# A change to a kernel

A Trainium2 kernel in raw Bass. Each change is traced through the code before it is run; then its result is given, and at the end why.

## The inputs

From the reference program:

~~~python
kernel_name = 'mk_recurrent_d2_jaxref_r8_99eb28'
~~~

The reference program's inputs, by name, type and shape:

~~~text
L0_attn_x: float32 [1, 2048, 128]
L0_attn_w_qkv: float32 [128, 384]
L0_attn_w_out: float32 [128, 128]
L0_attn_b_out: float32 [128]
L0_attn_gamma: float32 [128]
L0_attn_beta: float32 [128]
L0_ffn_attention_mask: float32 [4, 1, 512, 512]
L0_ffn_position_ids: int32 [4, 512]
L0_ffn_router_w: float32 [128, 1]
L0_ffn_router_b: float32 [1]
L0_ffn_wq: float32 [128, 128]
L0_ffn_wk: float32 [128, 128]
L0_ffn_wv: float32 [128, 128]
L0_ffn_wo: float32 [128, 128]
L0_ffn_w1: float32 [128, 512]
L0_ffn_w2: float32 [512, 128]
L0_ffn_ln1: float32 [128]
L0_ffn_ln2: float32 [128]
L1_attn_W_Q: float32 [16, 128, 64]
L1_attn_W_K: float32 [16, 128, 64]
L1_attn_W_V: float32 [16, 128, 64]
L1_attn_W_O: float32 [16, 64, 128]
L1_attn_b_Q: float32 [16, 64]
L1_attn_b_K: float32 [16, 64]
L1_attn_b_V: float32 [16, 64]
L1_attn_b_O: float32 [128]
L1_ffn_w_gate: int32 [384, 128]
L1_ffn_w_up: int32 [384, 128]
L1_ffn_w_down: int32 [128, 384]
~~~

## The kernel

This version passes the check below. Parts that the changes do not touch are left out, as marked.

~~~python
from contextlib import ExitStack
import math
import numpy as np
import concourse.bass as bass
from concourse import mybir
F32 = mybir.dt.float32
F32R = mybir.dt.float32r
BF16 = mybir.dt.bfloat16
I32 = mybir.dt.int32
ALU = mybir.AluOpType
ACT = mybir.ActivationFunctionType
AX_X = mybir.AxisListType.X
P = 128
S = 2048
D = 128
T = S // P
C = 512
NC = S // C
TC = C // P
H = 16
# ... lines 21 to 23 left out
GH = 4
# ... lines 25 to 28 left out
SEL = S // 8 - 1
SLOTS = SEL + 1
NS = SLOTS // P
# ... lines 32 to 40 left out
NEG = -1e30
# ... lines 42 to 44 left out
        self.engine, self.semaphore, self.steps = engine, semaphore, 0
# ... lines 46 to 59 left out
        def sb(name, shape, dt=F32):
            return ctx.enter_context(nc.sbuf_tensor(name, shape, dt))
        def sem(name):
            return ctx.enter_context(nc.semaphore(name))
# ... lines 64 to 89 left out
        v_projected = sem("v_projected")
# ... lines 91 to 94 left out
        bank = sh.bank
# ... lines 96 to 191 left out
def attention0(nc, a, sh):
    with ExitStack() as ctx:
        def sb(name, shape, dt=F32):
            return ctx.enter_context(nc.sbuf_tensor(name, shape, dt))
        def sem(name):
            return ctx.enter_context(nc.semaphore(name))
        VW = 32
        WR = 4
        NB = 2
# ... lines 201 to 215 left out
        weighted = sem("weighted")
# ... lines 217 to 220 left out
        bank = sh.bank
        score_bank = bank[0:GH]
        out_bank = bank[4]
# ... lines 224 to 227 left out
        def _(sp):
            for group in range(G):
# ... lines 230 to 232 left out
                heads = slice(group * GH * HD0, (group + 1) * GH * HD0)
# ... lines 234 to 243 left out
        def _(pool):
# ... lines 245 to 252 left out
            for group in range(G):
                if group >= NB:
                    pool.wait_ge(weighted, WR + (group - NB + 1) * NC * T)
                heads = sh.v0[:, :, group * GH * HD0:(group + 1) * GH * HD0]
# ... lines 257 to 259 left out
        def _(pe):
            def scores(par, done, kt, qc):
                for h in range(GH):
                    if h in ACT_HEADS:
                        pe.wait_ge(act_relu, (done + kt) * len(ACT_HEADS) + ACT_HEADS.index(h) + 1)
                    else:
                        pe.wait_ge(dve_relu, (done + kt) * len(DVE_HEADS) + DVE_HEADS.index(h) + 1)
# ... lines 267 to 269 left out
            def weigh(par, done, kt):
                pe.wait_ge(act_relu, (done + kt + 2) * len(ACT_HEADS))
                pe.wait_ge(dve_relu, (done + kt + 2) * len(DVE_HEADS))
                for h in range(GH):
                    last = nc.tensor.matmul(out_bank[h * VW:(h + 1) * VW, :], v_cols[par][:, kt, h, :],
                                            w[:, kt % WR, h, :], start=(kt == 0), stop=(kt == T - 1))
                last.then_inc(weighted, 1)
            with pe.Fori(0, G // NB) as pair:
                for par in range(NB):
                    with pe.Fori(0, NC) as qc:
                        pe.wait_ge(rows_loaded[par], (pair + 1) * (16 * LOADS))
                        pe.wait_ge(v_copied, pair * NB + (par + 1))
                        turn = pe.snap(pair * (NB * NC) + (par * NC) + qc)
                        done = pe.snap(turn * T)
                        scores(par, done, 0, qc)
                        for kt in range(1, T):
                            scores(par, done, kt, qc)
                            if kt == 1:
                                pe.wait_ge(out_copied, turn + 1)
                            weigh(par, done, kt - 1)
                        weigh(par, done, T - 1)
                        pe.wait_ge(out_copied, turn + 2)
                        pe.wait_ge(out_done, turn + 1)
# ... lines 293 to 297 left out
        def _(act):
            with act.Fori(0, G * NC) as turn:
                for kt in range(T):
                    act.wait_ge(weighted, turn * T + (kt + 1))
                    for h in ACT_HEADS:
                        act.wait_ge(scored, turn * (T * GH) + (kt * GH + h + 1))
                        nc.scalar.activation(w[:, kt % WR, h, :], score_bank[h], ACT.Relu).then_inc(act_relu, 1)
        @block.vector
        def _(dve):
            with dve.Fori(0, G) as group:
                with dve.Fori(0, NC) as qc:
                    turn = dve.snap(group * NC + qc)
                    for kt in range(T):
                        dve.wait_ge(weighted, turn * T + (kt + 1))
                        for h in DVE_HEADS:
                            dve.wait_ge(scored, turn * (T * GH) + (kt * GH + h + 1))
                            nc.vector.tensor_scalar(w[:, kt % WR, h, :], score_bank[h], 0.0, None, ALU.max)\
                                .then_inc(dve_relu, 1)
                    dve.wait_ge(weighted, turn * T + (WR + T))
                    nc.vector.tensor_copy(o_sb[:, :], out_bank).then_inc(out_copied, 1)
                    dve.wait_ge(out_turned, turn + 1)
                    nc.vector.tensor_scalar(den[:, :, :], turn_view[:, :, :, HD0], KERN_EPS * math.sqrt(HD0), None,
                                            ALU.add).then_inc(den_step, 1)
                    dve.wait_ge(den_step, turn * 2 + 1)
                    nc.vector.reciprocal(den[:, :, :], den[:, :, :]).then_inc(den_step, 1)
                    dve.wait_ge(den_step, turn * 2 + 2)
# ... lines 324 to 327 left out
def routed0(nc, a, sh):
    with ExitStack() as ctx:
        def sb(name, shape, dt=F32):
            return ctx.enter_context(nc.sbuf_tensor(name, shape, dt))
        def sem(name):
            return ctx.enter_context(nc.semaphore(name))
# ... lines 334 to 353 left out
        diag = sb("diag", [P, T, P])
# ... lines 355 to 378 left out
        prob = sb("prob", [P, H, NS, SEL])
        probT = sb("probT", [P, 4, NS, SLOTS])
        top = sb("top", [P, H, NS])
# ... lines 382 to 393 left out
        consts_set = sem("consts_set")
# ... lines 395 to 423 left out
        weighted = sem("weighted_sel")
# ... lines 425 to 439 left out
        bank = sh.bank
# ... lines 441 to 445 left out
        def _(sp):
# ... lines 447 to 460 left out
        def _(pool):
# ... lines 462 to 467 left out
            link(nc.gpsimd.affine_select(out=lower[:, :], in_=lower[:, :], compare_op=ALU.is_gt, fill=0.0,
                                         base=0, pattern=[[-1, P]], channel_multiplier=1))
            link(nc.gpsimd.memset(head_rows[:, :], 1.0 / math.sqrt(HD0)))
            link(nc.gpsimd.affine_select(out=head_rows[:, :], in_=head_rows[:, :], compare_op=ALU.is_ge, fill=0.0,
                                         base=0, pattern=[[-HD0, H]], channel_multiplier=1))
            nc.gpsimd.affine_select(out=head_rows[:, :], in_=head_rows[:, :], compare_op=ALU.is_ge, fill=0.0,
                                    base=HD0 - 1, pattern=[[HD0, H]], channel_multiplier=-1)\
                .then_inc(consts_set, 1)
        @block.vector
        def _(dve):
            link = Chain(dve, step)
            dve.wait_ge(router_loaded, 64)
            for t in range(T):
                last = nc.vector.tensor_tensor_reduce(out=diag[:, t, :], in0=sh.xa[:, t, 0:D], in1=router_b[:, :],
                                                      scale=1.0, scalar=0.0, op0=ALU.mult, op1=ALU.add,
# ... lines 483 to 492 left out
            dve.wait_ge(consts_set, 1)
# ... lines 494 to 536 left out
            def rms_norm(n, src, turn_bank):
                for s in range(NS):
                    last = nc.vector.tensor_tensor_reduce(out=hn[:, s, :], in0=src[:, s, 0:D], in1=src[:, s, 0:D],
                                                          scale=1.0, scalar=0.0, op0=ALU.mult, op1=ALU.add,
# ... lines 541 to 572 left out
            def mask_scores(h):
# ... lines 574 to 580 left out
                nc.vector.tensor_scalar(top[:, h, :], top[:, h, :], -1.0, None, ALU.mult).then_inc(masked, 1)
            def take_probs(h):
                dve.wait_ge(prob_turned, h + 1)
                if h >= 4:
                    dve.wait_ge(weighted, h - 3)
# ... lines 586 to 593 left out
            dve.wait_ge(weighted, H)
# ... lines 595 to 630 left out
            for c in range(NC):
                at = slice(c * TC, (c + 1) * TC)
# ... lines 633 to 637 left out
        def _(act):
            for n in range(NS * NC):
                s, c = n // NC, n % NC
                act.wait_ge(placed, n + 1)
                nc.scalar.copy(onehotT[:, s, c * C:(c + 1) * C], bank[c]).then_inc(placed_out, 1)
# ... lines 643 to 662 left out
            nc.scalar.activation(gate[:, 1, :], gate[:, 0, :], ACT.Exp, scale=-GELU_C).then_inc(gate_exp, 1)
            for c in range(NC):
                act.wait_ge(combined, c + 1)
                nc.scalar.activation(sig[:, c * TC:(c + 1) * TC, :], sig[:, c * TC:(c + 1) * TC, :], ACT.Exp,
                                     scale=-1.0).then_inc(sig_exp, 1)
        @block.tensor
        def _(pe):
# ... lines 670 to 699 left out
            def rows(r):
# ... lines 701 to 732 left out
            def score(h):
                pe.wait_ge(qkT_done, h + 1)
                if h >= 2:
                    pe.wait_ge(masked, h - 1)
                for s in range(NS):
                    last = nc.tensor.matmul(bank[h % 2][:, s * SLOTS:s * SLOTS + SEL], qT[:, h, s * P:(s + 1) * P],
                                            kT[:, 0:SEL], start=True, stop=True)
                last.then_inc(scored, 1)
# ... lines 741 to 749 left out
            def weigh(h):
                pe.wait_ge(probT_done, h + 1)
                for s in range(NS):
                    for k in range(NS):
                        last = nc.tensor.matmul(bank[4][:, s * D + h * HD0:s * D + (h + 1) * HD0],
                                                probT[0:SELS[k], h % 4, k, s * P:(s + 1) * P],
                                                vs[0:SELS[k], k, h * HD0:(h + 1) * HD0],
                                                start=(k == 0), stop=(k == NS - 1))
                last.then_inc(weighted, 1)
# ... lines 759 to 795 left out
def join0(nc, a, sh):
    with ExitStack() as ctx:
        def sb(name, shape, dt=F32):
            return ctx.enter_context(nc.sbuf_tensor(name, shape, dt))
        def sem(name):
            return ctx.enter_context(nc.semaphore(name))
        w_out = sb("w_out", [P, D])
        rows = sb("rows", [P, 3, D])
# ... lines 804 to 821 left out
        bank = sh.bank
        block = ctx.enter_context(nc.Block())
        @block.sync
        def _(sp):
            sp.dma_start(w_out[:, :], a["L0_attn_w_out"]).then_inc(w_loaded, 16)
            for n, name in enumerate(("b_out", "gamma", "beta")):
                sp.dma_start(rows[:, n, :], a["L0_attn_" + name].partition_broadcast(P)).then_inc(w_loaded, 16)
        @block.tensor
        def _(pe):
# ... lines 831 to 850 left out
        def _(act):
            for c in range(NC):
                act.wait_ge(turned, c + 1)
                nc.scalar.copy(oT[:, c * C:(c + 1) * C], bank[c]).then_inc(oT_done, 1)
# ... lines 855 to 857 left out
            for c in range(NC):
                act.wait_ge(xn_turned, c + 1)
                nc.scalar.copy(sh.xnT[:, c * C:(c + 1) * C], bank[c]).then_inc(xnT_done, 1)
        @block.vector
        def _(dve):
# ... lines 863 to 877 left out
            for c in range(NC):
                at = slice(c * TC, (c + 1) * TC)
# ... lines 880 to 894 left out
            for t in range(T):
                nc.vector.tensor_scalar(sh.xa[:, t, 0:D], sh.x[:, t, :], moments[:, t, 0:1], rstd[:, 1, t:t + 1],
                                        ALU.subtract, ALU.mult).then_inc(normed, 1)
def gated1(nc, a, sh):
    with ExitStack() as ctx:
        def sb(name, shape, dt=F32):
            return ctx.enter_context(nc.sbuf_tensor(name, shape, dt))
        def sem(name):
            return ctx.enter_context(nc.semaphore(name))
# ... lines 904 to 906 left out
        act_gate = sb("act_gate", [P, 2, C])
# ... lines 908 to 917 left out
        bank = sh.bank
        block = ctx.enter_context(nc.Block())
        @block.sync
        def _(sp):
            for n, name in enumerate(("w_gate", "w_up")):
# ... lines 923 to 926 left out
        def _(pe):
            for n in range(3):
                pe.wait_ge(w_scaled, n + 1)
                for f in range(F1T):
                    last = nc.tensor.transpose(bank[n][:, f * P:(f + 1) * P], w_real[:, n, f * P:(f + 1) * P],
                                               sh.ident[:, :])
                last.then_inc(w_turned, 1)
            pe.wait_ge(wT_done, 3)
            for f in range(F1T):
                for c in range(NC):
# ... lines 937 to 939 left out
                    for m in range(2):
                        last = nc.tensor.matmul(bank[2 * (n % 2) + m], wT[:, m, f * P:(f + 1) * P],
                                                sh.xnT[:, c * C:(c + 1) * C], start=True, stop=True)
# ... lines 943 to 952 left out
        def _(act):
            for n in range(3):
                act.wait_ge(w_turned, n + 1)
                nc.scalar.copy(wT[:, n, :], bank[n][:, 0:F1]).then_inc(wT_done, 1)
# ... lines 957 to 966 left out
        def _(dve):
            dve.wait_ge(w_loaded, 48)
            for n in range(3):
                nc.vector.tensor_scalar(w_real[:, n, :], w_int[:, n, :], Q_SCALE, None, ALU.mult).then_inc(w_scaled, 1)
            for n in range(F1T * NC):
                f, c = n // NC, n % NC
                dve.wait_ge(gate_act, n + 1)
                nc.vector.tensor_tensor(inner[:, f, c * C:(c + 1) * C], act_gate[:, n % 2, :], bank[2 * (n % 2) + 1],
                                        ALU.mult).then_inc(inner_done, 1)
def one(ap, n, axis):
    if isinstance(n, int):
        return ap[n] if axis == 0 else ap[:, n]
    if axis == 0:
        return ap[bass.ds(n, 1)].rearrange("o m d -> (o m) d")
    if len(ap.shape) == 3:
        return ap[:, bass.ds(n, 1), :].rearrange("p o m -> p (o m)")
    return ap[:, bass.ds(n, 1), :, :].rearrange("p o t d -> p (o t) d")
def column(bias, m, h, part):
    return bias[part, m, h:h + 1] if isinstance(h, int) else bias[part, m, bass.ds(h, 1)]
def attention1(nc, a, sh, out):
    with ExitStack() as ctx:
        def sb(name, shape, dt=F32):
            return ctx.enter_context(nc.sbuf_tensor(name, shape, dt))
# ... lines 990 to 1016 stand in the diff
        prob = sb("prob1", [P, PR, 2, C])
        acc = sb("acc", [P, 2, C])
        z = sb("z", [P, C])
        part_max = sb("part_max", [P, T, NC])
        neg_max = sb("neg_max", [P, T])
# ... lines 1022 to 1028 stand in the diff
        rows_loaded1 = sem("rows_loaded1")
        wo_loaded = sem("wo_loaded")
        qk_loaded = [sem(f"qk_loaded{n}") for n in range(2)]
        v_loaded = [sem(f"v_loaded{n}") for n in range(2)]
        consts_set = sem("consts1_set")
        pool_step = sem("pool1_step")
        bias_turned = sem("bias_turned")
        bias_done = sem("bias_done")
# ... lines 1037 to 1051 stand in the diff
        mixed = sem("mixed1")
        inv_done = sem("inv_done")
        sum_done = sem("sum_done")
# ... lines 1055 to 1098 stand in the diff
            sp.wait_ge(v_done, 2 * T)
            for h in range(2):
                load_v(h, h)
# ... lines 1102 to 1108 stand in the diff
            for c in range(NC):
                sp.wait_ge(result_done, c + 1)
                sp.dma_start(out[0].rearrange("(t p) d -> p t d", p=P)[:, c * TC:(c + 1) * TC, :],
                             attn[:, c * TC:(c + 1) * TC, :]).then_inc(stored, 16)
# ... lines 1113 to 1359 stand in the diff
                    t = qc * TC + j
                    last = nc.vector.scalar_tensor_tensor(out=attn[:, t, :], in0=mix_bank[:, j * P:(j + 1) * P],
# ... lines 1362 to 1387 stand in the diff
    "L0_ffn_wv", "L0_ffn_wo", "L0_ffn_w1", "L0_ffn_w2", "L0_ffn_ln1", "L0_ffn_ln2",
    "L1_attn_W_Q", "L1_attn_W_K", "L1_attn_W_V", "L1_attn_W_O", "L1_attn_b_Q", "L1_attn_b_K", "L1_attn_b_V",
    "L1_attn_b_O", "L1_ffn_w_gate", "L1_ffn_w_up", "L1_ffn_w_down",
]
def build(nc, a, out):
    with ExitStack() as ctx:
        sh = Shared()
        def sb(name, shape, dt=F32):
            return ctx.enter_context(nc.sbuf_tensor(name, shape, dt))
        sh.x = sb("x", [P, T, D])
        sh.xa = sb("xa", [P, T, D + 2])
        sh.xnT = sb("xnT", [P, S])
        sh.g = sb("g", [P, T, D])
        sh.ident = sb("ident", [P, P])
        sh.ones = sb("ones", [P, P])
        sh.psum = ctx.enter_context(nc.psum_tensor("psum", [P, 8, C], F32))
        sh.bank = [sh.psum[:, b, :] for b in range(8)]
        sh.parts_dram = nc.dram_tensor("parts_dram", [2, PARTS, D, S], BF16, kind="Internal").ap()
        with ExitStack() as layer0:
            sh.v0 = layer0.enter_context(nc.sbuf_tensor("v0", [P, T, D], F32))
            sh.o0 = layer0.enter_context(nc.sbuf_tensor("o0", [P, T, H, HD0], F32))
# ... lines 1409 to 1414 left out
def kernel(**inputs):
# ... lines 1416 to 1419 left out
    for name in INPUTS:
        array = np.ascontiguousarray(inputs[name])
        arrays["in_" + name] = array
        a[name] = nc.dram_tensor("in_" + name, array.shape, mybir.dt.from_np(array.dtype), kind="ExternalInput").ap()
    out = nc.dram_tensor("out", (1, S, D), F32, kind="ExternalOutput").ap()
# ... lines 1425 to 1427 left out
~~~

## The check

Each version is built for the chip and then run in the instruction-level simulator with its race detector on. The run must end, and the outputs must be finite and agree with the reference within bounds. A version can fail by a data race, a semaphore race, a deadlock, NaN or inf, wrong values, a read of memory that it has not written, or a refusal by the build. The simulator fills memory that was never written with NaN and refuses most reads of bytes that still belong to an earlier tile. The race detector takes semaphore waits and drains, with what follows from them, as order. Queue order serves between TensorE's matmuls and transposes, except in the row-tile case below; on another engine it does not order a compute instruction's write after an earlier compute instruction's read, whatever the distance. It also counts as data races, when nothing orders them, two engines on one PSUM bank and 32-partition quadrant, reads included; two matmuls from different row tiles of one tiling mode into one bank and quadrant; and two Pool instructions in which different Q7 cores both read or both write the same 16 partitions, the cores being counted from each operand's start partition. A wait on an engine's compute instruction covers its earlier compute instructions. Most reads of SBUF or PSUM bytes last written under another tensor's name are refused, padding included.

## Change 1, to the kernel above

~~~diff
--- before.py
+++ after.py
@@ -990,27 +990,55 @@
         def sem(name):
             return ctx.enter_context(nc.semaphore(name))
         W = HD1
+        TOP, LOW = slice(0, W), slice(W, 2 * W)
         PR = 4
+        LEAD = 2
         SCALE = 1.0 / math.sqrt(HD1)
         PAIRS = [(qc, j) for qc in range(NC) for j in range(2 * qc + 2)]
         NPAIR = len(PAIRS)
-        PROJ = 2 * NC
-        MAXES = [(i, c) for i in range(T) for c in range(i // TC + 1)]
-        UNITS = PROJ + len(MAXES)
-        SPREAD = NPAIR - 3
-        DIAG = 2 * NC
         BODY = 2
-        wq = [sb(f"wq{n}", [P, 2 * W]) for n in range(2)]
-        wk = [sb(f"wk{n}", [P, 2 * W]) for n in range(2)]
+        maxima = [[("maximum", (i, c)) for i in range(qc * TC, (qc + 1) * TC) for c in range(qc + 1)]
+                  for qc in range(NC)]
+        UNIT = [("project", 0), ("project", 1)] + maxima[0]
+        for qc in range(1, NC):
+            UNIT += [("project", qc + 1)] if qc + 1 < NC else []
+            UNIT += maxima[qc][:3] + [("turn", qc - 1)] + maxima[qc][3:]
+        UNIT += [("turn", NC - 1)]
+        UNITS = len(UNIT)
+        PROJECT = [UNIT.index(("project", c)) for c in range(NC)]
+        TURN = [UNIT.index(("turn", c)) for c in range(NC)]
+        GAPS = 4
+        HOLD = {"project": 6, "maximum": 2, "turn": 3}
+        SPREAD = (NPAIR - 2) * GAPS
+        slot_units = [[] for _ in range(NPAIR * GAPS)]
+        BANK, free, ready = [], [0, 0], {}
+        for u, (kind, what) in enumerate(UNIT):
+            after = {"project": 0, "maximum": ready.get(("project", what[0] // TC)) if kind == "maximum" else 0,
+                     "turn": ready.get(("chunk", what))}[kind]
+            b = 0 if free[0] <= free[1] else 1
+            slot = min(max(u * SPREAD // UNITS, free[b], after, 0), NPAIR * GAPS - 1)
+            BANK.append(b)
+            slot_units[slot].append(u)
+            free[b] = slot + HOLD[kind]
+            if kind == "project":
+                ready[kind, what] = slot + HOLD[kind]
+            elif kind == "maximum":
+                ready["chunk", what[0] // TC] = slot + HOLD[kind] + 1
+        FREES = [2 if kind == "project" else 1 for kind, _ in UNIT]
+        FREED = [sum(FREES[v] for v in range(u + 1) if BANK[v] == BANK[u]) for u in range(UNITS)]
+        BANK_FREES = [sum(FREES[u] for u in range(UNITS) if BANK[u] == b) for b in range(2)]
+        SUM_STEP = [qc * (qc + 1) + 2 * qc + 2 for qc in range(NC - 1)] + [NPAIR - 1]
+        CHUNK_END = [(qc + 1) * (qc + 2) - 1 for qc in range(NC)]
+        wkq = [sb(f"wkq{n}", [P, 2 * W]) for n in range(2)]
         wo = sb("wo", [P, H, D])
-        bias = sb("bias", [P, 2, H])
+        bias = sb("bias", [P, H])
         row_o = sb("row_o", [P, D])
         q_hi = [sb(f"q_hi{n}", [P, S], F32R) for n in range(2)]
         k_both = [sb(f"k_both{n}", [P, S], F32R) for n in range(2)]
         q_lo = [sb(f"q_lo{n}", [P, S], F32R) for n in range(2)]
         k_hi = [sb(f"k_hi{n}", [P, S], F32R) for n in range(2)]
-        k_tmp = sb("k_tmp", [P, C], F32R)
         causal = sb("causal", [P, P], BF16)
+        never = sb("never", [P, P], BF16)
         ident_b = sb("ident_b", [P, P], BF16)
         v_all = sb("v_all", [P, H, T, W])
         v_head = [sb(f"v_head{n}", [P, T, W]) for n in range(2)]
@@ -1022,7 +1050,7 @@
         inv = sb("inv", [P, TC])
         attn = sh.xa[:, :, 0:D]
         rows = prob[:, 0, :, :].rearrange("p m c -> p (m c)")
-        bias_rows = acc[0:H, 0, 0:4 * W].rearrange("h (m w) -> h m w", m=2)
+        bias_rows = acc[0:H, 0, 0:2 * W]
         wv = v_head[0][:, :, :].rearrange("p t d -> p (t d)")
         bias_loaded = sem("bias_loaded")
         wv_loaded = sem("wv_loaded")
@@ -1037,15 +1065,12 @@
         v_projected = sem("v1_projected")
         v_done = sem("v1_done")
         prep_filled = sem("prep_filled")
-        prep_freed = sem("prep_freed")
+        prep_freed = [sem(f"prep_freed{b}") for b in range(2)]
         act_split = sem("act_split")
         max_done = sem("max_done")
-        max_turned = sem("max_turned")
-        max_copied = sem("max_copied")
         part_step = sem("part_step")
         st_filled = sem("st_filled")
         exp_done = sem("exp_done")
-        diag_masked = sem("diag_masked")
         weighted = sem("weighted1")
         summed = sem("summed")
         z_copied = sem("z_copied")
@@ -1055,44 +1080,47 @@
         added = sem("added")
         result_step = sem("result_step")
         act_passed = sem("act_passed")
-        pool_passed = sem("pool_passed")
         result_done = sem("result_done")
         stored = sem("stored")
         bank = sh.bank
         st_slot = [sh.psum[:, 2 * n:2 * n + 2, :] for n in range(2)]
+        v_bank = bank[0:4]
         prep_bank = bank[4:6]
+        sum_bank = prep_bank[0]
         out_bank = bank[6]
         mix_bank = bank[7]
         block = ctx.enter_context(nc.Block())
-        def first_column(qc, j):
-            return max(0, 2 * j * P - qc * C)
-        def units_of(n):
-            return range(min(UNITS, UNITS * n // SPREAD), min(UNITS, UNITS * (n + 1) // SPREAD))
+        def first_column(qc, j, m=0):
+            return max(0, (2 * j + m) * P - qc * C)
+        def wait_freed(engine, h, u, extra=0):
+            engine.wait_ge(prep_freed[BANK[u]], h * BANK_FREES[BANK[u]] + (FREED[u] + extra))
         def heads(engine, body):
             with engine.Fori(0, H // BODY - 1) as n:
                 for p in range(BODY):
                     body(engine.snap(n * BODY + p), p, True)
             for p in range(BODY):
                 body(H - BODY + p, p, p < BODY - 1)
+        def ahead(h, p, n, more):
+            if n + LEAD < NPAIR:
+                return [(h, p, n + LEAD)]
+            return [(h + 1, 1 - p, n + LEAD - NPAIR)] if more else []
         @block.sync
         def _(sp):
-            for m, name in enumerate(("b_Q", "b_K")):
-                for n in range(2):
-                    sp.dma_start(bias_rows[:, m, n * W:(n + 1) * W], a["L1_attn_" + name]).then_inc(bias_loaded, 16)
+            for m, name in enumerate(("b_K", "b_Q")):
+                sp.dma_start(bias_rows[:, m * W:(m + 1) * W], a["L1_attn_" + name]).then_inc(bias_loaded, 16)
             sp.dma_start(wv.rearrange("m (h d) -> m h d", d=W), a["L1_attn_W_V"].rearrange("h m d -> m h d"))\
                 .then_inc(wv_loaded, 16)
+            def load_qk(h, p):
+                for n, name in enumerate(("W_K", "W_Q")):
+                    sp.dma_start(wkq[p][:, n * W:(n + 1) * W], one(a["L1_attn_" + name], h, 0))\
+                        .then_inc(qk_loaded[p], 16)
+            def load_v(h, p):
+                sp.dma_start(v_head[p][:, :, :], one(v_all, h, 1)).then_inc(v_loaded[p], 16)
+            load_qk(0, 0)
             sp.dma_start(rows[:, :], a["L1_attn_b_V"].rearrange("h d -> (h d)").partition_broadcast(P))\
                 .then_inc(rows_loaded1, 16)
             sp.dma_start(row_o[:, :], a["L1_attn_b_O"].partition_broadcast(P)).then_inc(rows_loaded1, 16)
-            def load_qk(h, p):
-                for tile, name in ((wq[p], "W_Q"), (wk[p], "W_K")):
-                    for n in range(2):
-                        sp.dma_start(tile[:, n * W:(n + 1) * W], one(a["L1_attn_" + name], h, 0))\
-                            .then_inc(qk_loaded[p], 16)
-            def load_v(h, p):
-                sp.dma_start(v_head[p][:, :, :], one(v_all, h, 1)).then_inc(v_loaded[p], 16)
-            for h in range(2):
-                load_qk(h, h)
+            load_qk(1, 1)
             for n in range(2):
                 sp.dma_start(wo[n * W:(n + 1) * W, :, :], a["L1_attn_W_O"].rearrange("h d m -> d h m"))\
                     .then_inc(wo_loaded, 16)
@@ -1102,7 +1130,7 @@
             with sp.Fori(0, H // BODY - 1) as n:
                 for p in range(BODY):
                     h = sp.snap(n * BODY + p)
-                    sp.wait_ge(prep_filled, h * UNITS + PROJ)
+                    sp.wait_ge(prep_filled, h * UNITS + (PROJECT[-1] + 1))
                     load_qk(h + 2, p)
                     sp.wait_ge(weighted, (h + 1) * NPAIR + PR)
                     load_v(h + 2, p)
@@ -1113,247 +1141,254 @@
             sp.wait_ge(stored, 16 * NC)
         @block.gpsimd
         def _(pool):
-            pool.sem_inc(prep_freed, 2)
             pool.sem_inc(exp_done, 2)
             pool.sem_inc(weighted, PR)
             pool.sem_inc(summed, PR)
             pool.sem_inc(sum_done, 2)
             pool.sem_inc(mixed, 1)
             pool.sem_inc(inv_done, 1)
+            pool.sem_inc(z_copied, 1)
             pool.sem_inc(added, 1)
             link = Chain(pool, pool_step)
             link(nc.gpsimd.memset(causal[:, :], 0.0))
             link(nc.gpsimd.affine_select(out=causal[:, :], in_=causal[:, :], compare_op=ALU.is_ge, fill=NEG,
                                          base=0, pattern=[[-1, P]], channel_multiplier=1))
+            link(nc.gpsimd.memset(never[:, :], NEG))
             link(nc.gpsimd.tensor_copy(ident_b[:, :], sh.ident[:, :]))
             for n in range(2):
-                link(nc.gpsimd.memset(k_hi[n][W:W + 1, :].bitcast(F32), 1.0))
-            nc.gpsimd.memset(part_max[:, :, :], -3.0e38).then_inc(consts_set, 1)
+                last = nc.gpsimd.memset(k_hi[n][W:W + 1, :].bitcast(F32), 1.0)
+            last.then_inc(consts_set, 1)
             def body(h, p, more):
-                diag = 0
                 for n, (qc, j) in enumerate(PAIRS):
-                    q0 = first_column(qc, j)
                     pool.wait_ge(exp_done, h * NPAIR + (n + 3))
                     pair = prob[:, n % PR, :, :]
-                    if j >= 2 * qc:
-                        pool.sem_inc(pool_passed, 1)
-                        wide = pair[:, :, q0:q0 + 2 * P]
-                        nc.gpsimd.affine_select(out=wide, in_=wide, compare_op=ALU.is_ge, fill=0.0, base=0,
-                                                pattern=[[-P, 2], [1, 2 * P]], channel_multiplier=-1)\
-                            .then_inc(diag_masked, 1)
-                        diag += 1
-                        pool.wait_ge(diag_masked, h * DIAG + diag)
                     sums = acc[:, qc % 2, :]
                     if j == 0:
                         pool.wait_ge(sum_done, h * NC + (qc + 1))
                         nc.gpsimd.tensor_tensor(sums, pair[:, 0, :], pair[:, 1, :], ALU.add).then_inc(summed, 1)
                     else:
+                        q0, q1 = first_column(qc, j), first_column(qc, j, 1)
                         pool.wait_ge(summed, h * NPAIR + (n + PR))
                         nc.gpsimd.tensor_tensor(sums[:, q0:C], sums[:, q0:C], pair[:, 0, q0:C], ALU.add)\
                             .then_inc(part_step, 1)
                         pool.wait_ge(part_step, h * (NPAIR - NC) + (n - qc))
-                        nc.gpsimd.tensor_tensor(sums[:, q0:C], sums[:, q0:C], pair[:, 1, q0:C], ALU.add)\
+                        nc.gpsimd.tensor_tensor(sums[:, q1:C], sums[:, q1:C], pair[:, 1, q1:C], ALU.add)\
                             .then_inc(summed, 1)
             heads(pool, body)
         @block.tensor
         def _(pe):
-            pe.wait_ge(bias_loaded, 64)
-            for m in range(2):
-                last = nc.tensor.transpose(mix_bank[:, m * H:(m + 1) * H], bias_rows[:, m, :], sh.ident[0:H, 0:H])
-            last.then_inc(bias_turned, 1)
-            pe.wait_ge(wv_loaded, 16)
-            for t in range(T):
-                for n in range(2):
-                    u = 2 * t + n
-                    if u >= 2:
-                        pe.wait_ge(v_done, u - 1)
-                    nc.tensor.matmul(prep_bank[n], sh.xnT[:, t * P:(t + 1) * P], wv[:, n * C:(n + 1) * C],
-                                     start=True, stop=True).then_inc(v_projected, 1)
-            pe.wait_ge(v_done, 2 * T)
-            pe.wait_ge(consts_set, 1)
-            pe.wait_ge(bias_done, 1)
+            pe.wait_ge(bias_loaded, 32)
+            nc.tensor.transpose(mix_bank[:, 0:H], bias_rows, sh.ident[0:H, 0:H]).then_inc(bias_turned, 1)
+            def project_v(u):
+                t, n = u // 2, u % 2
+                if u >= len(v_bank):
+                    pe.wait_ge(v_done, u - len(v_bank) + 1)
+                nc.tensor.matmul(v_bank[u % len(v_bank)], sh.xnT[:, t * P:(t + 1) * P], wv[:, n * C:(n + 1) * C],
+                                 start=True, stop=True).then_inc(v_projected, 1)
             def prepare_unit(h, p, u):
-                pe.wait_ge(prep_freed, h * UNITS + (u + 1))
-                to = prep_bank[u % 2]
-                if u < PROJ:
-                    c = u // 2
-                    last = nc.tensor.matmul(to, (wq if u % 2 == 0 else wk)[p][:, :], sh.xnT[:, c * C:(c + 1) * C],
+                kind, what = UNIT[u]
+                to = prep_bank[BANK[u]]
+                before = FREED[u] - FREES[u]
+                if before or not (isinstance(h, int) and h == 0):
+                    pe.wait_ge(prep_freed[BANK[u]], h * BANK_FREES[BANK[u]] + before)
+                if kind == "project":
+                    last = nc.tensor.matmul(to, wkq[p][:, :], sh.xnT[:, what * C:(what + 1) * C],
                                             start=True, stop=True)
-                else:
-                    if u == PROJ:
-                        pe.wait_ge(prep_freed, h * UNITS + (PROJ + 2))
-                    i, c = MAXES[u - PROJ]
+                elif kind == "maximum":
+                    i, c = what
+                    if c == 0 and i % TC == 0:
+                        wait_freed(pe, h, PROJECT[i // TC])
                     n = min(C, (i + 1) * P - c * C)
                     diagonal = c == i // TC
                     last = nc.tensor.matmul(to[:, 0:n], q_hi[p][:, i * P:(i + 1) * P], k_both[p][:, c * C:c * C + n],
                                             start=True, stop=not diagonal)
                     if diagonal:
                         last = nc.tensor.matmul(to[:, n - P:n], ident_b[:, :], causal[:, :], start=False, stop=True)
+                else:
+                    pe.wait_ge(max_done, h * NC + (what + 1))
+                    for j in range(TC):
+                        t = what * TC + j
+                        last = nc.tensor.transpose(to[0:1, j * P:(j + 1) * P], neg_max[:, t:t + 1], sh.ident[:, :])
                 last.then_inc(prep_filled, 1)
-            def turn_max(h):
-                pe.wait_ge(max_done, h + 1)
-                for c in range(NC):
-                    if c >= 2:
-                        pe.wait_ge(max_copied, h * NC + (c - 1))
-                    for j in range(TC):
-                        t = c * TC + j
-                        last = nc.tensor.transpose(prep_bank[c % 2][0:1, j * P:(j + 1) * P], neg_max[:, t:t + 1],
-                                                   sh.ident[:, :])
-                    last.then_inc(max_turned, 1)
-            def score(h, p, n):
+            def score_half(h, p, n, m):
                 qc, j = PAIRS[n]
-                q0 = first_column(qc, j)
+                if m == 0:
+                    pe.wait_ge(exp_done, h * NPAIR + (n + 1))
+                    if j == 0:
+                        wait_freed(pe, h, TURN[qc])
+                q0 = first_column(qc, j, m)
                 at = slice(qc * C + q0, (qc + 1) * C)
-                pe.wait_ge(exp_done, h * NPAIR + (n + 1))
-                for m in range(2):
-                    kt = slice((2 * j + m) * P, (2 * j + m + 1) * P)
-                    to = st_slot[n % 2][:, m, q0:C]
-                    nc.tensor.matmul(to, k_both[p][:, kt], q_hi[p][:, at], start=True, stop=False)
-                    last = nc.tensor.matmul(to, k_hi[p][0:W + 1, kt], q_lo[p][0:W + 1, at], start=False, stop=True)
-                last.then_inc(st_filled, 1)
+                kt = slice((2 * j + m) * P, (2 * j + m + 1) * P)
+                bank_m = st_slot[n % 2][:, m, :]
+                diagonal = j >= 2 * qc
+                if diagonal and m == 1:
+                    nc.tensor.matmul(bank_m[:, q0 - P:q0], ident_b[:, :], never[:, :], start=True, stop=True)
+                nc.tensor.matmul(bank_m[:, q0:C], k_both[p][:, kt], q_hi[p][:, at], start=True, stop=False)
+                last = nc.tensor.matmul(bank_m[:, q0:C], k_hi[p][0:W + 1, kt], q_lo[p][0:W + 1, at],
+                                        start=False, stop=not diagonal)
+                if diagonal:
+                    last = nc.tensor.matmul(bank_m[:, q0:q0 + P], causal[:, :], ident_b[:, :], start=False, stop=True)
+                if m == 1:
+                    last.then_inc(st_filled, 1)
             def weigh(h, p, n):
                 qc, j = PAIRS[n]
-                q0 = first_column(qc, j)
-                if j >= 2 * qc:
-                    pe.wait_ge(diag_masked, h * DIAG + (2 * qc + j - 2 * qc + 1))
-                else:
-                    pe.wait_ge(exp_done, h * NPAIR + (n + 3))
+                pe.wait_ge(exp_done, h * NPAIR + (n + 3))
                 if j == 0:
-                    pe.wait_ge(inv_done, h * NC + (qc + 1))
+                    pe.wait_ge(z_copied, h * NC + (qc + 1))
                 for m in range(2):
+                    q0 = 0 if j == 0 else first_column(qc, j, m)
                     last = nc.tensor.matmul(out_bank[m * W:(m + 1) * W, q0:C], v_head[p][:, 2 * j + m, :],
                                             prob[:, n % PR, m, q0:C], start=(j == 0), stop=(j == 2 * qc + 1))
                 last.then_inc(weighted, 1)
             def mix(h, qc):
                 turn = h * NC + qc
-                pe.wait_ge(z_copied, turn + 1)
-                pe.wait_ge(summed, h * NPAIR + ((qc + 1) * (qc + 2) + PR))
-                for j in range(TC):
-                    last = nc.tensor.matmul(out_bank[:, j:j + 1], acc[:, qc % 2, j * P:(j + 1) * P], sh.ones[:, 0:1],
-                                            start=True, stop=True)
-                last.then_inc(sum_done, 1)
+                pe.wait_ge(z_copied, turn + 2)
                 pe.wait_ge(added, turn + 1)
                 for j in range(TC):
                     last = nc.tensor.matmul(mix_bank[:, j * P:(j + 1) * P], z[:, j * P:(j + 1) * P], one(wo, h, 1),
                                             start=True, stop=True)
                 last.then_inc(mixed, 1)
-            pe.wait_ge(qk_loaded[0], 64)
-            for u in range(UNITS):
-                prepare_unit(0, 0, u)
-            turn_max(0)
+            def take_sums(h, qc, before):
+                pe.wait_ge(prep_freed[0], before)
+                pe.wait_ge(summed, h * NPAIR + (CHUNK_END[qc] + 1 + PR))
+                for j in range(TC):
+                    last = nc.tensor.matmul(sum_bank[:, j:j + 1], acc[:, qc % 2, j * P:(j + 1) * P], sh.ones[:, 0:1],
+                                            start=True, stop=True)
+                last.then_inc(sum_done, 1)
+                pe.wait_ge(inv_done, h * NC + (qc + 2))
+            pe.wait_ge(wv_loaded, 16)
+            pe.wait_ge(rows_loaded1, 32)
+            pe.wait_ge(consts_set, 1)
+            pe.wait_ge(bias_done, 1)
+            pe.wait_ge(qk_loaded[0], 32)
+            for s in range(NPAIR * GAPS):
+                if s % 2 == 0 and s < 4 * T:
+                    project_v(s // 2)
+                for u in slot_units[s]:
+                    prepare_unit(0, 0, u)
+            pe.wait_ge(v_done, 2 * T)
             pe.wait_ge(wo_loaded, 32)
+            for n in range(LEAD):
+                for m in range(2):
+                    score_half(0, 0, n, m)
             def body(h, p, more):
+                pe.wait_ge(v_loaded[p], (h + (2 - p)) * 8)
                 if more:
-                    pe.wait_ge(qk_loaded[1 - p], (h + (p + 2)) * 32)
-                pe.wait_ge(max_copied, (h + 1) * NC)
-                pe.wait_ge(v_loaded[p], (h + (2 - p)) * 8)
+                    pe.wait_ge(qk_loaded[1 - p], (h + (p + 2)) * 16)
+                freed = 0
                 for n, (qc, j) in enumerate(PAIRS):
-                    score(h, p, n)
-                    if more:
-                        for u in units_of(n):
-                            prepare_unit(h + 1, 1 - p, u)
-                    if more and n == SPREAD:
-                        turn_max(h + 1)
-                    if j == 1 and qc > 0:
-                        mix(h, qc - 1)
-                    if n > 0:
-                        weigh(h, p, n - 1)
-                weigh(h, p, NPAIR - 1)
-                mix(h, NC - 1)
+                    for gap in range(GAPS):
+                        if gap == 1:
+                            weigh(h, p, n)
+                        if gap >= 2:
+                            for args in ahead(h, p, n, more):
+                                score_half(*args, gap - 2)
+                        if more:
+                            for u in slot_units[n * GAPS + gap]:
+                                prepare_unit(h + 1, 1 - p, u)
+                                if BANK[u] == 0:
+                                    freed = FREED[u]
+                    if n in CHUNK_END:
+                        mix(h, CHUNK_END.index(n))
+                    if n in SUM_STEP:
+                        take_sums(h, SUM_STEP.index(n), (h + 1) * BANK_FREES[0] + freed)
             heads(pe, body)
         @block.scalar
         def _(act):
             act.wait_ge(bias_turned, 1)
-            nc.scalar.copy(bias[:, :, :], mix_bank[:, 0:2 * H].rearrange("p (m h) -> p m h", m=2)).then_inc(bias_done, 1)
+            nc.scalar.copy(bias[:, :], mix_bank[:, 0:H]).then_inc(bias_done, 1)
             act.wait_ge(bias_done, 1)
-            def split(h, p, u):
-                c = u // 2
-                at = slice(c * C, (c + 1) * C)
-                act.wait_ge(prep_filled, h * UNITS + (u + 1))
-                act.sem_inc(act_passed, 1)
-                src = prep_bank[u % 2]
-                whole, top, low = slice(0, P), slice(0, W), slice(W, P)
-                if u % 2 == 0:
-                    nc.scalar.activation(q_hi[p][:, at], src, ACT.Identity, bias=column(bias, 0, h, whole))\
+            def prepare_unit(h, p, u):
+                kind, what = UNIT[u]
+                src = prep_bank[BANK[u]]
+                if kind != "maximum":
+                    at = slice(what * C, (what + 1) * C)
+                    act.wait_ge(prep_filled, h * UNITS + (u + 1))
+                    act.sem_inc(act_passed, 1)
+                if kind == "project":
+                    bias_k = bias[TOP, h:h + 1] if isinstance(h, int) else bias[TOP, bass.ds(h, 1)]
+                    bias_q = bias[LOW, h:h + 1] if isinstance(h, int) else bias[LOW, bass.ds(h, 1)]
+                    nc.scalar.activation(k_both[p][TOP, at], src[TOP, :], ACT.Identity, bias=bias_k)
+                    nc.scalar.activation(q_hi[p][LOW, at], src[LOW, :], ACT.Identity, bias=bias_q)\
                         .then_inc(act_split, 1)
-                else:
-                    nc.scalar.activation(k_both[p][top, at], src[top, :], ACT.Identity, bias=column(bias, 1, h, top))
-                    nc.scalar.activation(k_hi[p][top, at], src[top, :], ACT.Identity, bias=column(bias, 1, h, top))
-                    if c:
-                        act.wait_ge(prep_freed, h * UNITS + (u + 1))
-                        act.sem_inc(act_passed, 1)
-                    nc.scalar.activation(k_tmp[low, :], src[low, :], ACT.Identity, bias=column(bias, 1, h, low))\
-                        .then_inc(act_split, 1)
-            def copy_max(h, p):
-                for c in range(NC):
-                    act.wait_ge(max_turned, h * NC + (c + 1))
-                    nc.scalar.copy(q_lo[p][W:W + 1, c * C:(c + 1) * C], prep_bank[c % 2][0:1, :])\
-                        .then_inc(max_copied, 1)
-            for u in range(PROJ):
-                split(0, 0, u)
-            copy_max(0, 0)
+                    nc.scalar.activation(q_hi[p][TOP, at], src[LOW, :], ACT.Identity, bias=bias_q)
+                    nc.scalar.activation(k_hi[p][TOP, at], src[TOP, :], ACT.Identity, bias=bias_k)\
+                        .then_inc(prep_freed[BANK[u]], 1)
+                elif kind == "turn":
+                    nc.scalar.copy(q_lo[p][W:W + 1, at], src[0:1, :]).then_inc(prep_freed[BANK[u]], 1)
+            def exponentials(h, n):
+                qc, j = PAIRS[n]
+                q0 = first_column(qc, j)
+                act.wait_ge(st_filled, h * NPAIR + (n + 1))
+                act.wait_ge(weighted, h * NPAIR + (n + 1))
+                act.wait_ge(summed, h * NPAIR + (n + 1))
+                nc.scalar.activation(prob[:, n % PR, :, q0:C], st_slot[n % 2][:, :, q0:C], ACT.Exp, scale=SCALE)\
+                    .then_inc(exp_done, 1)
+            for s in range(NPAIR * GAPS):
+                for u in slot_units[s]:
+                    prepare_unit(0, 0, u)
+            for n in range(LEAD):
+                exponentials(0, n)
             def body(h, p, more):
-                for n, (qc, j) in enumerate(PAIRS):
-                    q0 = first_column(qc, j)
-                    act.wait_ge(st_filled, h * NPAIR + (n + 1))
-                    act.wait_ge(weighted, h * NPAIR + (n + 1))
-                    act.wait_ge(summed, h * NPAIR + (n + 1))
-                    nc.scalar.activation(prob[:, n % PR, :, q0:C], st_slot[n % 2][:, :, q0:C], ACT.Exp, scale=SCALE)\
-                        .then_inc(exp_done, 1)
-                    if more:
-                        for u in units_of(n):
-                            if u < PROJ:
-                                split(h + 1, 1 - p, u)
-                    if more and n == SPREAD:
-                        copy_max(h + 1, 1 - p)
+                for n in range(NPAIR):
+                    for gap in range(GAPS):
+                        if more:
+                            for u in slot_units[n * GAPS + gap]:
+                                prepare_unit(h + 1, 1 - p, u)
+                    for head, _, pair in ahead(h, p, n, more):
+                        exponentials(head, pair)
             heads(act, body)
         @block.vector
         def _(dve):
             link = Chain(dve, result_step)
             dve.wait_ge(rows_loaded1, 32)
-            for t in range(T):
-                for n in range(2):
-                    u = 2 * t + n
-                    dve.wait_ge(v_projected, u + 1)
-                    half = slice(n * H // 2, (n + 1) * H // 2)
-                    nc.vector.tensor_tensor(v_all[:, half, t, :], prep_bank[n].rearrange("p (h d) -> p h d", d=W),
-                                            rows[:, n * C:(n + 1) * C].rearrange("p (h d) -> p h d", d=W), ALU.add)\
-                        .then_inc(v_done, 1)
             link(nc.vector.tensor_copy(attn[:, :, :], row_o[:, :].unsqueeze(1).to_broadcast([P, T, D])))
-            dve.wait_ge(consts_set, 1)
             dve.wait_ge(bias_done, 1)
-            def consume(h, p, u):
-                src = prep_bank[u % 2]
-                if u < PROJ:
-                    c = u // 2
-                    at = slice(c * C, (c + 1) * C)
-                    dve.wait_ge(act_split, h * PROJ + (u + 1))
-                    part, lo, hi = ((slice(0, W), q_lo[p][0:W, at], q_hi[p][0:W, at]) if u % 2 == 0 else
-                                    (slice(W, P), k_both[p][W:P, at], k_tmp[W:P, :]))
-                    nc.vector.scalar_tensor_tensor(out=lo, in0=src[part, :], scalar=column(bias, u % 2, h, part),
-                                                   in1=hi.bitcast(F32), op0=ALU.add, op1=ALU.subtract)\
-                        .then_inc(prep_freed, 1)
-                else:
-                    i, c = MAXES[u - PROJ]
+            def bias_v(u):
+                t, n = u // 2, u % 2
+                half = slice(n * H // 2, (n + 1) * H // 2)
+                dve.wait_ge(v_projected, u + 1)
+                nc.vector.tensor_tensor(v_all[:, half, t, :], v_bank[u % len(v_bank)].rearrange("p (h d) -> p h d", d=W),
+                                        rows[:, n * C:(n + 1) * C].rearrange("p (h d) -> p h d", d=W), ALU.add)\
+                    .then_inc(v_done, 1)
+            def prepare_unit(h, p, u):
+                kind, what = UNIT[u]
+                src = prep_bank[BANK[u]]
+                if kind == "project":
+                    at = slice(what * C, (what + 1) * C)
+                    bias_k = bias[TOP, h:h + 1] if isinstance(h, int) else bias[TOP, bass.ds(h, 1)]
+                    bias_q = bias[LOW, h:h + 1] if isinstance(h, int) else bias[LOW, bass.ds(h, 1)]
+                    dve.wait_ge(act_split, h * NC + (what + 1))
+                    nc.vector.scalar_tensor_tensor(out=k_both[p][LOW, at], in0=src[TOP, :], scalar=bias_k,
+                                                   in1=k_both[p][TOP, at].bitcast(F32),
+                                                   op0=ALU.add, op1=ALU.subtract)
+                    nc.vector.scalar_tensor_tensor(out=q_lo[p][TOP, at], in0=src[LOW, :], scalar=bias_q,
+                                                   in1=q_hi[p][LOW, at].bitcast(F32),
+                                                   op0=ALU.add, op1=ALU.subtract)\
+                        .then_inc(prep_freed[BANK[u]], 1)
+                elif kind == "maximum":
+                    i, c = what
                     n = min(C, (i + 1) * P - c * C)
                     dve.wait_ge(prep_filled, h * UNITS + (u + 1))
                     nc.vector.tensor_reduce(part_max[:, i, c:c + 1], src[:, 0:n], AX_X, ALU.max)\
-                        .then_inc(prep_freed, 1)
-                    if u == UNITS - 1:
-                        dve.wait_ge(prep_freed, (h + 1) * UNITS + 2)
+                        .then_inc(prep_freed[BANK[u]], 1)
+                    if (i + 1) % TC == 0 and c == i // TC:
+                        for b in range(2):
+                            wait_freed(dve, h, max(v for v in range(u + 1) if BANK[v] == b and UNIT[v][0] == "maximum"))
                         if not (isinstance(h, int) and h == 0):
-                            dve.wait_ge(max_turned, h * NC)
-                        nc.vector.tensor_reduce(neg_max[:, :], part_max[:, :, :], AX_X, ALU.max, negate=True)\
-                            .then_inc(max_done, 1)
+                            dve.wait_ge(prep_filled, (h - 1) * UNITS + (TURN[c] + 1))
+                        tiles = slice(c * TC, (c + 1) * TC)
+                        nc.vector.tensor_reduce(neg_max[:, tiles], part_max[:, tiles, 0:c + 1], AX_X, ALU.max,
+                                                negate=True).then_inc(max_done, 1)
             def copy_out(h, qc):
                 turn = h * NC + qc
-                dve.wait_ge(weighted, h * NPAIR + ((qc + 1) * (qc + 2) + PR))
+                dve.wait_ge(weighted, h * NPAIR + (CHUNK_END[qc] + 1 + PR))
                 dve.wait_ge(mixed, turn + 1)
                 nc.vector.tensor_copy(z[:, :], out_bank).then_inc(z_copied, 1)
             def add(h, qc):
                 turn = h * NC + qc
                 dve.wait_ge(sum_done, turn + 3)
-                nc.vector.reciprocal(inv[:, :], out_bank[:, 0:TC]).then_inc(inv_done, 1)
+                nc.vector.reciprocal(inv[:, :], sum_bank[:, 0:TC]).then_inc(inv_done, 1)
                 dve.wait_ge(inv_done, turn + 2)
                 dve.wait_ge(mixed, turn + 2)
                 for j in range(TC):
@@ -1362,26 +1397,30 @@
                                                           scalar=inv[:, j:j + 1], in1=attn[:, t, :],
                                                           op0=ALU.mult, op1=ALU.add)
                 last.then_inc(added, 1)
-            for u in range(UNITS):
-                consume(0, 0, u)
-            def body(h, p, more):
-                for n, (qc, j) in enumerate(PAIRS):
-                    if j == 1 and qc > 0:
-                        copy_out(h, qc - 1)
-                    if more:
-                        for u in units_of(n):
-                            consume(h + 1, 1 - p, u)
-                    if j == 1 and qc > 0:
-                        add(h, qc - 1)
-                copy_out(h, NC - 1)
-                add(h, NC - 1)
-            heads(dve, body)
-            dve.wait_ge(added, H * NC + 1)
-            for c in range(NC):
-                at = slice(c * TC, (c + 1) * TC)
+            def finish(qc):
+                at = slice(qc * TC, (qc + 1) * TC)
+                dve.wait_ge(added, (H - 1) * NC + (qc + 2))
                 link(nc.vector.tensor_tensor(attn[:, at, :], attn[:, at, :], sh.g[:, at, :], ALU.mult))
                 nc.vector.tensor_tensor(attn[:, at, :], attn[:, at, :], sh.x[:, at, :], ALU.add)\
                     .then_inc(result_done, 1)
+            for s in range(NPAIR * GAPS):
+                if s % 2 == 0 and s < 4 * T:
+                    bias_v(s // 2)
+                for u in slot_units[s]:
+                    prepare_unit(0, 0, u)
+            def body(h, p, more):
+                for n in range(NPAIR):
+                    for gap in range(GAPS):
+                        if gap == 1 and n in CHUNK_END:
+                            copy_out(h, CHUNK_END.index(n))
+                        if more:
+                            for u in slot_units[n * GAPS + gap]:
+                                prepare_unit(h + 1, 1 - p, u)
+                    if n in SUM_STEP:
+                        add(h, SUM_STEP.index(n))
+                        if isinstance(h, int) and h == H - 1:
+                            finish(SUM_STEP.index(n))
+            heads(dve, body)
 INPUTS = [
     "L0_attn_x", "L0_attn_w_qkv", "L0_attn_w_out", "L0_attn_b_out", "L0_attn_gamma", "L0_attn_beta",
     "L0_ffn_attention_mask", "L0_ffn_position_ids", "L0_ffn_router_w", "L0_ffn_router_b", "L0_ffn_wq", "L0_ffn_wk",
~~~

### Trace

1. Hunks, all in `attention1`.
- Constants: a `UNIT` schedule with `BANK`, `FREED`, `slot_units`; `wkq` replaces `wq`/`wk`; `bias` [P,H]; `never` added; `k_tmp` removed.
- `bias_rows` becomes [H,2W]. `prep_freed` splits per bank; `max_turned`, `max_copied`, `diag_masked`, `pool_passed` go.
- `v_bank` = banks 0-3, `sum_bank` = bank 4.
- SP: two DMAs per head, `qk_loaded` +32; new reload wait.
- Pool: `z_copied` seed 1, no `prep_freed` seed, no `part_max` memset, no diagonal select.
- PE: V projection interleaved with head 0 units, `score_half` with mask matmuls, `take_sums`, `LEAD`.
- ACT and DVE: new `prepare_unit`; `finish` moves into the last head.

2. Numbers. NC=4, TC=4, T=16, NPAIR=20, W=64 (wkq is 2W=128 wide). Maxima number 4+8+12+16=40, so UNITS=48. Order: u0,u1 project 0,1; u2-5 maxima; u6 project 2; u7-9; u10 turn 0; u11-15; u16 project 3; u17-19; u20 turn 1; u21-29; u30-32; u33 turn 2; u34-46; u47 turn 3. SPREAD=72, base slot floor(1.5u). CHUNK_END=[1,5,11,19], SUM_STEP=[2,6,12,19].

Schedule by hand (unit: bank, slot): u0 b0,0; u1 b1,1; u2 b0,6; u3 b1,7; u4 b0,8; u5 b1,9 (chunk 0 ready 12); u6 b0,10 (free 16); u7 b1,11; u8 b1,13; u9 b1,15; u10 b0,16; u11 b1,17; u12 b0,19; u13 b1,19; u14 b0,21; u15 b1,22; u16 b0,24. Slots do not fall along this stretch, so slot order equals unit order and `prep_filled >= u+1` names unit u. u47 has base 70 and lands below the cap 79, before `ahead` scores the next head at n=18 gap 2 (slot 74) if the schedule keeps pace with the base; a later landing would be a deadlock on `wait_freed(TURN[0])` only, which is u10 and long done.

3. DMA counts. `bias_loaded` 2×16=32 matches. `qk_loaded[p]` gains 32 per head. Body h=0,p=0 waits `qk_loaded[1] >= 2*16=32`; h=1,p=1 waits `qk_loaded[0] >= (1+3)*16=64`, the second load. The reload waits `prep_filled >= h*48+17`, after project 3 of head h, the last read of `wkq[p]`. Closed.

4. ACT and DVE on one project bank. Does DVE read the bank while ACT still reads it? ACT issues four activations on `src`: TOP, then LOW with `.then_inc(act_split, 1)`, then
`nc.scalar.activation(q_hi[p][TOP, at], src[LOW, :], ...)` and
`nc.scalar.activation(k_hi[p][TOP, at], src[TOP, :], ...).then_inc(prep_freed[BANK[u]], 1)`.
DVE waits only `dve.wait_ge(act_split, h * NC + (what + 1))`, then reads `in0=src[TOP, :]` and `in0=src[LOW, :]`. For h=0, u0: bank 4, `act_split >= 1`, met at the second activation. The third (partitions 64-127) and fourth (0-63) activations come after that increment. DVE's first instruction reads 0-63, its second 64-127. The interleave looks meant to keep the two in opposite halves, but no semaphore holds it: ACT's fourth read of TOP has no wait on DVE's first read of TOP, and DVE's second read of LOW has no wait on ACT's third. Other DVE waits before u0: `rows_loaded1`, `result_step` (raised by DVE's own copy into `attn`), `bias_done`, `v_projected >= 1`; none follows ACT's third or fourth instruction. ACT's waits in this unit: `prep_filled >= 1` alone. So two engines read bank 4 in the same quadrants with no order. The Trainium skill, PSUM — Partial Sum Buffer, states that a ScalarE read with a VectorE read on one bank and quadrant raises the collision error, and the check counts that as a data race. In the earlier code `act_split` sat on the last activation of each split, so DVE followed every ACT read; that order is lost.

5. Does something stop the run before u0? PE: bias transpose of [16,128] into `mix_bank[:, 0:16]`, ordered by `bias_turned`. `project_v(0)` writes bank 0 after `wv_loaded`; the unit u0 skips its wait since `before`=0 and h=0. `bias` is fully written by one copy. Nothing fails earlier at run time.

6. Operand legality. ACT reads partitions 64-127 and writes 0-63 with bias at 64-127; DVE writes LOW from TOP inputs. The SBUF inputs of each `scalar_tensor_tensor` share a start: `bias_k` and `k_both[TOP]` at 0, `bias_q` and `q_hi[LOW]` at 64. The Trainium skill, VectorE: DVE Perf Modes, names differing SBUF input starts as the refusal, which these avoid. Whether the builder accepts an output shifted by 64 partitions on ACT, the Trainium skill does not say; a refusal remains a minor possibility.

7. `prep_freed[b]` is raised by both ACT and DVE on a project. PE waits for full sums `before`, which include both increments, and a bank's next unit cannot be filled sooner, so each wait value has one meaning. The DVE wait on the last maxima of each bank comes while a later unit in that bank could add increments only after PE passed the same count. No ambiguity found.

8. `part_max` without its memset: the reduce reads `part_max[:, tiles, 0:c + 1]`, exactly the columns written for chunk c, after `wait_freed` on both banks. The rewrite of `neg_max` waits `prep_filled` at the previous head's TURN[c]+1. Closed by those lines.

9. `v_bank` against `st_slot`: `pe.wait_ge(v_done, 2 * T)` precedes the first `score_half`; 32 projections arise from even s<64. `rows` aliases `prob[:,0]`; its last read is covered by the same wait through `st_filled`.

10. Mask matmuls, pair (0,0), m=1: `never` overwrites columns 0:128 with start; the next start clears bits only, data stays NEG; the causal matmul adds on 128:256 where bits are set. exp gives 0 there. For m=0 `causal.T` masks key greater than query. Values hold. The two `k_hi` memsets touch different tensors on partition 64 with the same core.

11. `take_sums` in bank 4: waits `prep_freed[0]` up to the last issued bank-0 unit, then `inv_done >= h*4+qc+2` before further writes. At n=2 u6 (slot 10) is in bank 4, and DVE handles it before `add`. For the last head the count is 16×BANK_FREES[0], the full total. `z_copied` seed 1: `mix` turn 0 waits 2, `weigh` j=0, qc=0 waits 1. No cycle found.

12. Weighing. The unordered ACT and DVE reads of bank 4 in step 4 occur on the first unit of head 0 on every schedule, since no wait orders them. A build refusal of the partition shift is possible but unsupported. The remaining places close. The forecast is a data race, a PSUM bank conflict.

Verdict before the run: it fails with a data race (chance of passing: 9 in 100).

### Result

The version failed with a data race.

~~~text
PsumBankConflict: PSUM bank conflict (core 0): DVE READ(psum) and the earlier Activation READ(psum) both use PSUM bank 4, partitions 0-31, and nothing orders them: the earlier instruction is Activation instruction #618 and engine DVE is only synchronized with Activation instructions through #616.
Prior Instruction I-5819 : ACT Activation out=[dt.float32r@k_hi0_set:[[2048, 64], [1, 512]]] in=[dt.float32@psum_set+2048:[[4096, 64], [1, 512]], dt.float32@bias_set:[[16, 64], [1, 1]], 1, 0] func=ActivationFunctionType.Identity  update:S[prep_freed0]++1
Current Instruction I-6442 : DVE TensorScalarPtr wait:S[act_split]>=1 out=[dt.float32r@k_both0_set+131072:[[2048, 64], [1, 512]]] in=[dt.float32@psum_set+2048:[[4096, 64], [1, 512]], dt.float32@bias_set:[[16, 64], [1, 1]], dt.float32@k_both0_set:[[2048, 64], [1, 512]]] op0=AluOpType.add reverse0=False op1=AluOpType.subtract reverse1=False apply_transpose=False is_tensor_scalar_addr=False is_scalar_tensor_tensor=True is_tensor_tensor_scan=False negate_second_output=False 
~~~

## Trying a fix

Step 4 found it. Activation #618 is the fourth activation, into `k_hi0`; `act_split>=1` covers only #616, the second. DVE's `k_both0` instruction reads bank 4 unordered. The repair raises `act_split` on the fourth activation and leaves the project unit's only `prep_freed` count to DVE.

~~~diff
--- before.py
+++ after.py
@@ -1025,5 +1025,5 @@
             elif kind == "maximum":
                 ready["chunk", what[0] // TC] = slot + HOLD[kind] + 1
-        FREES = [2 if kind == "project" else 1 for kind, _ in UNIT]
+        FREES = [1 for _ in UNIT]
         FREED = [sum(FREES[v] for v in range(u + 1) if BANK[v] == BANK[u]) for u in range(UNITS)]
         BANK_FREES = [sum(FREES[u] for u in range(UNITS) if BANK[u] == b) for b in range(2)]
@@ -1310,9 +1310,8 @@
                     bias_q = bias[LOW, h:h + 1] if isinstance(h, int) else bias[LOW, bass.ds(h, 1)]
                     nc.scalar.activation(k_both[p][TOP, at], src[TOP, :], ACT.Identity, bias=bias_k)
-                    nc.scalar.activation(q_hi[p][LOW, at], src[LOW, :], ACT.Identity, bias=bias_q)\
-                        .then_inc(act_split, 1)
+                    nc.scalar.activation(q_hi[p][LOW, at], src[LOW, :], ACT.Identity, bias=bias_q)
                     nc.scalar.activation(q_hi[p][TOP, at], src[LOW, :], ACT.Identity, bias=bias_q)
                     nc.scalar.activation(k_hi[p][TOP, at], src[TOP, :], ACT.Identity, bias=bias_k)\
-                        .then_inc(prep_freed[BANK[u]], 1)
+                        .then_inc(act_split, 1)
                 elif kind == "turn":
                     nc.scalar.copy(q_lo[p][W:W + 1, at], src[0:1, :]).then_inc(prep_freed[BANK[u]], 1)
~~~

`act_split` now follows all four ACT reads, so both DVE reads come after them. DVE's second instruction frees the bank, and PE's wait on it covers ACT as well. `FREES` of 1 per unit keeps `FREED`, `BANK_FREES` and the sums waits matched to the increments. ACT waits for nothing new, so no cycle arises. The remaining risk is a second fault in this large change that the first race hid. Chance of passing: 84 in 100.

The patched version passed the check.

The run confirms that `act_split` on the fourth activation orders both DVE reads and that a `FREES` of 1 per unit keeps the bank counts consistent; the patched version was not run on a chip. The patch cures the fault. It gives up a permitted overlap: DVE's TOP read beside ACT's third read, which is of LOW and so in other quadrants. The two hunks were tested only together.

## Why change 1 failed

The rule comes from the message and the Trainium skill, PSUM — Partial Sum Buffer: two engines may not use one bank and quadrant at once, reads included. Before the change `act_split` rose on the last ACT read of each bank, so a wait for it covered them all.

A chip would be harmed if the reads overlap (not run): that page states the collision raises an error and colliding readers mostly get wrong data.

The trace in hindsight. The forecast was right, decided by step 4, which named the reported pair. The second pair it named (ACT's third read, DVE's LOW read) is not in the message, and the patched version orders it too.

Step 8 stands: for every chunk the two `wait_freed` calls cover the last maximum in each bank before the reduce over `part_max[:, tiles, 0:c + 1]`. Step 7 describes the failing version; in the patched one only DVE raises `prep_freed` on a project unit.

Step 6's doubt is settled: the build accepted the 64-partition shift. Step 2 took W=64 from left-out lines (the message's 64 partitions confirm it), and it computed slots only through u16.

To carry over. When one engine reads or writes a PSUM bank several times and signals a second engine partway through, list each access after the increment by quadrant. Check that a wait orders it against every access, reads included, that the second engine makes to the same bank and quadrant.
